# A change to a kernel

A Trainium2 kernel in raw Bass for eight cores. Each change is traced through the code before it is run; then its result is given, and at the end why.

## The inputs

From the reference program:

~~~python
kernel_name = 'mk_recurrent_d1_jaxref_2048_92a1a1'
def setup_inputs(seed: int = 0):
    np.random.seed(seed)
    _w = jnp.asarray
    def _L0_attn_setup():
        import jax, jax.numpy as jnp
        import numpy as np
        import math
        D_MODEL = 2048
        NUM_HEAD = 16
        HEAD_DIM = D_MODEL // NUM_HEAD
        def _trunc_normal(key, shape, std):
            return jax.random.truncated_normal(key, -3.0, 3.0, shape, dtype=jnp.float32) * std
        key = jax.random.key(seed)
        kx, kp, ko = jax.random.split(key, 3)
        b, s = (4, 2048)
        x = jax.random.normal(kx, (b, s, D_MODEL), dtype=jnp.float32)
        sigma_p = math.sqrt(2.0 / (D_MODEL + 3 * D_MODEL))
        w_project = _trunc_normal(kp, (3 * D_MODEL, D_MODEL), sigma_p)
        sigma_o = math.sqrt(2.0 / (D_MODEL + D_MODEL))
        w_out = _trunc_normal(ko, (D_MODEL, D_MODEL), sigma_o)
        return {'x': x, 'w_project': w_project, 'w_out': w_out}
    _L0_attn_in = _L0_attn_setup()
    def _L0_ffn_setup():
        import jax, jax.numpy as jnp
        import numpy as np
        ZERO_POINT = 128.0
        def _dequant(wq, scale):
            return (wq.astype(jnp.float32) - ZERO_POINT) * scale[:, None]
        key = jax.random.key(seed)
        ks = jax.random.split(key, 7)
        H, I = (2048, 8192)
        B, S = (2, 2048)
        hidden_state = jax.random.normal(ks[0], (B, S, H), dtype=jnp.float32)
        gate_w = jax.random.randint(ks[1], (I, H), 0, 256, dtype=jnp.int32)
        up_w = jax.random.randint(ks[2], (I, H), 0, 256, dtype=jnp.int32)
        down_w = jax.random.randint(ks[3], (H, I), 0, 256, dtype=jnp.int32)
        gate_scale = jax.random.uniform(ks[4], (I,), dtype=jnp.float32) * 0.02
        up_scale = jax.random.uniform(ks[5], (I,), dtype=jnp.float32) * 0.02
        down_scale = jax.random.uniform(ks[6], (H,), dtype=jnp.float32) * 0.02
        return {'hidden_state': hidden_state, 'gate_w': gate_w, 'gate_scale': gate_scale, 'up_w': up_w, 'up_scale': up_scale, 'down_w': down_w, 'down_scale': down_scale}
    _L0_ffn_in = _L0_ffn_setup()
    _d = {
        "L0_attn_x": _L0_attn_in["x"],
        "L0_attn_w_project": _L0_attn_in["w_project"],
        "L0_attn_w_out": _L0_attn_in["w_out"],
        "L0_ffn_gate_w": _L0_ffn_in["gate_w"],
        "L0_ffn_gate_scale": _L0_ffn_in["gate_scale"],
        "L0_ffn_up_w": _L0_ffn_in["up_w"],
        "L0_ffn_up_scale": _L0_ffn_in["up_scale"],
        "L0_ffn_down_w": _L0_ffn_in["down_w"],
        "L0_ffn_down_scale": _L0_ffn_in["down_scale"],
    }
    _x0 = _d["L0_attn_x"]
    _d["L0_attn_x"] = jax.random.normal(jax.random.fold_in(jax.random.key(seed), 1), (16, 2048, 2048), dtype=_x0.dtype)
    del _x0
    return _d
~~~

## The kernel

This version passes the check below. Parts that the changes do not touch are left out, as marked.

~~~python
import numpy as np
import ml_dtypes
from contextlib import ExitStack
import concourse.bass as bass
import concourse.mybir as mybir
from concourse.bass_utils import run_bass_kernel_spmd
F32 = mybir.dt.float32
BF16 = mybir.dt.bfloat16
I32 = mybir.dt.int32
AF = mybir.ActivationFunctionType
ALU = mybir.AluOpType
AX = mybir.AxisListType
bfloat16 = ml_dtypes.bfloat16
D = 2048
S = 2048
NH = 16
IFF = 8192
NCORE = 8
NSEQ = 2
DC = D // 128
ICN = IFF // 128
NT = S // 128
NG = NSEQ * NH
# ... lines 24 to 32 stand in the diff
KQ_SLOTS = (5, 7, 8, 10, 11, 12, 14, 15)
V_SLOTS = (0, 1, 2, 3, 4, 6, 9, 13)
LN_SLOTS = sorted([16 * gi for gi in range(1, 14)] + [16 * gi + 7 for gi in (11, 12, 13)])
def acc_uses_of_prologue():
    return [("K", 0, 0), ("Q", 0, 0)] + [("V", 0, tt) for tt in range(OPEN - 1)]
# ... lines 38 to 46 left out
def ln_slot(g):
    for k, first in enumerate(LN_SLOTS):
        if first <= g < first + 6:
            return NT + k, g - first
    return None, None
def acc_uses_of_slot(g):
    out = []
    if g < NSLOT:
# ... lines 55 to 61 left out
        elif gi + 1 < NG:
            if i in KQ_SLOTS:
                j = KQ_SLOTS.index(i)
                out.append(("KQ"[j % 2], gi + 1, j // 2))
            elif pair < NG // 2:
                out.append(("V", pair, (gi % 2) * 8 + V_SLOTS.index(i)))
# ... lines 68 to 70 left out
def pt_uses_of_slot(g):
# ... lines 72 to 74 left out
    u, at = ln_slot(g)
    if at in (4, 5):
        out.append(("L", u, at - 4))
# ... lines 78 to 81 left out
    ACC[use] = len(ACC)
PTU = {}
for use in [("L", tt, half) for tt in range(OPEN) for half in range(2)] + [
# ... lines 85 to 90 stand in the diff
    nc = bass.Bass("TRN2", target_bir_lowering=False, dynamic_dma_scratch_size=2048)
    x_in = nc.dram_tensor("x", [NSEQ, S, D], F32, kind="ExternalInput")
    xT_in = nc.dram_tensor("xT", [NSEQ, D, S], F32, kind="ExternalInput")
    wqk_in = nc.dram_tensor("wqk", [NH, 2, 128, D], F32, kind="ExternalInput")
    wv_in = nc.dram_tensor("wv", [NH // 2, 128, 2 * D], F32, kind="ExternalInput")
    wo_in = nc.dram_tensor("wo", [DC, 128, D], F32, kind="ExternalInput")
    wg_in = nc.dram_tensor("wg", [ICN, 128, D], I32, kind="ExternalInput")
    wu_in = nc.dram_tensor("wu", [ICN, 128, D], I32, kind="ExternalInput")
    wd_in = nc.dram_tensor("wd", [DC, 4, 128, D], I32, kind="ExternalInput")
    gs_in = nc.dram_tensor("gs", [128, ICN], F32, kind="ExternalInput")
    us_in = nc.dram_tensor("us", [128, ICN], F32, kind="ExternalInput")
    ds_in = nc.dram_tensor("ds", [128, DC], F32, kind="ExternalInput")
    mask_in = nc.dram_tensor("mask", [128, 128], BF16, kind="ExternalInput")
    ident_in = nc.dram_tensor("ident", [128, 128], BF16, kind="ExternalInput")
# ... lines 105 to 110 stand in the diff
    gs_sb = sb("gs_sb", [128, ICN], F32, c0)
    us_sb = sb("us_sb", [128, ICN], F32, c0 + 256)
    ds_sb = sb("ds_sb", [128, DC], F32, c0 + 512)
    mask_sb = sb("mask_sb", [128, 128], BF16, c0 + 576)
    ident_sb = sb("ident_sb", [128, 128], BF16, c0 + 832)
    c1 = c0 + 1088
    bnst = [sb(f"bnst{p}", [128, 24], F32, c1 + 96 * p) for p in range(2)]
    c2 = c1 + 192
    mv = [sb(f"mv{p}", [128, 2], F32, c2 + 32 * p) for p in range(2)]
    lnv = [sb(f"lnv{p}", [128, 1], F32, c2 + 64 + 32 * p) for p in range(2)]
    rstd = [sb(f"rstd{p}", [128, 1], F32, c2 + 128 + 32 * p) for p in range(2)]
    nmx = [sb(f"nmx{p}", [128, 1], F32, c2 + 192 + 32 * p) for p in range(2)]
    zs = [sb(f"zs{p}", [128, 1], F32, c2 + 256 + 32 * p) for p in range(2)]
    rz = [sb(f"rz{p}", [128, 1], F32, c2 + 320 + 32 * p) for p in range(2)]
    eps_sb = sb("eps_sb", [128, 1], F32, c2 + 384)
    X = c2 + 416
    xnT = sb("xnT", [128, NT, DC, 128], BF16, X)
    act_x = sb("act_x", [128, CH // 128, DC, 128], BF16, X)
    act_ao = sb("act_ao", [128, NH, CH], BF16, X)
    raw_i = [sb(f"raw_i{k}", [128, D], I32, X + 32768 + 8192 * k) for k in range(RAW)]
    raw_f = [sb(f"raw_f{k}", [128, D], F32, X + 32768 + 8192 * k) for k in range(RAW)]
    H = X + 65536
    h_all = sb("h_all", [128, ICN, CH], BF16, H)
    q_sb = [sb(f"q_sb{k}", [128, S], BF16, H + 4096 * k) for k in range(2)]
    k_sb = [sb(f"k_sb{k}", [128, S], BF16, H + 8192 + 4096 * k) for k in range(2)]
    v_sb = [sb(f"v_sb{k}", [128, NT, 256], BF16, at) for k, at in enumerate(
        (H + 16384, H + 24576, H + 131072 + 12288))]
    wqk_sb = [sb(f"wqk_sb{k}", [128, 2, DC, 128], BF16, H + 32768 + 8192 * k) for k in range(2)]
    wv_sb = [sb(f"wv_sb{k}", [128, DC, 256], BF16, H + 49152 + 8192 * k) for k in range(2)]
    B2 = H + 65536
    p_sb = [sb(f"p_sb{k}", [128, S], F32, B2 + 8192 * k) for k in range(2)]
    pn_sb = [sb(f"pn_sb{k}", [128, S], BF16, B2 + 16384 + 4096 * k) for k in range(2)]
    pT = [sb("pT_even", [128, 12, 512], BF16, B2 + 24576), sb("pT_odd", [128, 16, 512], BF16, B2 + 36864)]
    ao_st = [sb(f"ao_st{k}", [128, 512], BF16, B2 + 53248 + 1024 * k) for k in range(2)]
    F2 = H + 131072
# ... lines 146 to 159 stand in the diff
            return es.enter_context(nc.semaphore(name))
        ps = es.enter_context(nc.psum_tensor("ps", [128, 4096], F32))
        def s_psum(i, lo, hi):
            base = (i % 2) * 1024 if i < 8 else 0
            return ps[:, base + lo:base + hi]
        def pt_psum(r):
            b = 4 + r % 2
            return ps[:, b * 512:(b + 1) * 512].bitcast(BF16)
        def acc_psum(r, lo, hi):
            b = 6 + r % 2
            return ps[:, b * 512 + lo:b * 512 + hi]
        ident_ld, mask_ld, scale_ld = sem("ident_ld"), sem("mask_ld"), sem("scale_ld")
        xa_in = [sem(f"xa_in{k}") for k in range(3)]
        xb_in = sem("xb_in")
        xnd_out = sem("xnd_out")
        xnT_in = [sem(f"xnT_in{k}") for k in range(4)]
        wqk_in_done = [sem(f"wqk_ld{k}") for k in range(2)]
# ... lines 177 to 183 stand in the diff
        act_lnv, act_rstd, act_exp = sem("act_lnv"), sem("act_rstd"), sem("act_exp")
        act_pt, act_acc, act_silu = sem("act_pt"), sem("act_acc"), sem("act_silu")
        dve_eps, dve_bn, dve_mv, dve_xn = sem("dve_eps"), sem("dve_bn"), sem("dve_mv"), sem("dve_xn")
        dve_max, dve_rz, dve_pn, dve_pt = sem("dve_max"), sem("dve_rz"), sem("dve_pn"), sem("dve_pt")
# ... lines 188 to 204 stand in the diff
            eng.dma_start(out=xa0[1][:], in_=x_in[0][128:256, :]).then_inc(xa_in[1], 16)
            eng.dma_start(out=mask_sb[:], in_=mask_in.ap()).then_inc(mask_ld, 16)
            for tt in range(2, NT):
                if tt >= 3:
                    eng.wait_ge(dve_xn, tt - 2)
                eng.dma_start(out=xa0[tt % 3][:], in_=x_in[0][tt * 128:(tt + 1) * 128, :]).then_inc(xa_in[tt % 3], 16)
            eng.dma_start(out=gs_sb[:], in_=gs_in.ap()).then_inc(scale_ld, 16)
            eng.dma_start(out=us_sb[:], in_=us_in.ap()).then_inc(scale_ld, 16)
            eng.dma_start(out=ds_sb[:], in_=ds_in.ap()).then_inc(scale_ld, 16)
            for tt in range(NT):
# ... lines 215 to 259 stand in the diff
            def load_wqk(gi):
                if gi >= 2:
                    eng.wait_ge(pe_acc, ACC[("Q", gi - 2, 3)] + 1)
# ... lines 263 to 270 left out
            def store_xn(u):
                half0, half1 = PTU[("L", u, 0)], PTU[("L", u, 1)]
                for r in (half0, half1):
                    eng.wait_ge((act_pt, dve_pt)[r % 2], r // 2 + 1)
# ... lines 275 to 280 stand in the diff
                store_xn(u)
            load_wqk(1)
            load_wv(1)
            for g in range(NSLOT + 2):
# ... lines 285 to 289 left out
                for kind, b, _ in acc_uses_of_slot(g):
                    if kind == "AV":
                        eng.wait_ge(act_acc, ACC[("AV", b, 0)] + 1)
                        s, h, qg = b // 64, (b // 4) % NH, b % 4
                        eng.dma_start(out=aod[s, :, h, qg * 512:(qg + 1) * 512], in_=ao_st[b % 2][:]
                                      ).then_inc(ao_out[b % 2], 16)
                for kind, u, half in pt_uses_of_slot(g):
                    if kind == "L" and half == 1:
# ... lines 298 to 303 stand in the diff
                eng.dma_start(out=yT_out[q // 2, ot * 128:(ot + 1) * 128, (q % 2) * CH:(q % 2 + 1) * CH],
                              in_=xt_sb[n % 2][:]).then_inc(y_out[n % 2], 16)
        def vector_prog(eng):
# ... lines 307 to 314 left out
            def normalise(u, xt, xn):
                p = u % 2
                eng.wait_ge(act_rstd, u + 1)
                eng.tensor_scalar(xn[:], xt[:], mv[p][:, 0:1], rstd[p][:], ALU.subtract, ALU.mult).then_inc(dve_xn, 1)
            def evacuate_pt(use):
                kind, a, b = use
# ... lines 321 to 324 left out
                if kind == "P":
# ... lines 326 to 330 left out
                    dst = pT[blk % 2][:, 8 * b:8 * b + n, (i % 4) * 128:(i % 4 + 1) * 128]
                    eng.tensor_copy(dst, pt_psum(r)[:, 0:n * 128].rearrange("p (k t) -> p k t", t=128)
                                    ).then_inc(dve_pt, 1)
                else:
                    if a >= NT + 1:
                        eng.wait_ge(xnd_out, 16 * a)
# ... lines 337 to 350 stand in the diff
                bn_half(tt, xa0[tt % 3], 0)
                bn_half(tt, xa0[tt % 3], 1)
                bn_final(tt)
            def normalise_tile(tt):
                if tt >= 2:
                    eng.wait_ge(pe_pt, PTU[("L", tt - 2, 1)] + 1)
                normalise(tt, xa0[tt % 3], xn0[tt % 2])
            bn_tile(0)
            for tt in range(OPEN):
                bn_tile(tt + 1)
                normalise_tile(tt)
                if tt:
                    evacuate_pt(("L", tt - 1, 1))
            evacuate_pt(("L", OPEN - 1, 1))
            for g in range(NSLOT + 2):
                i = g % NT
                if g < NSLOT:
                    w = (i + 1) * 128
                    eng.wait_ge(pe_s, g + 1)
                    eng.reduce_max(nmx[g % 2][:], s_psum(i, 0, w), axis=AX.X, negate=True).then_inc(dve_max, 1)
                if 1 <= g <= NSLOT:
# ... lines 372 to 378 left out
                    eng.tensor_scalar(pn_sb[a % 2][:, 0:w], p_sb[a % 2][:, 0:w], rz[a % 2][:], None,
                                      ALU.mult, ALU.bypass).then_inc(dve_pn, 1)
                u, at = ln_slot(g)
                if at == 0:
                    eng.wait_ge(xb_in, 16 * (u - NT + 1))
                    bn_half(u, xa1, 0)
                if at == 1:
                    bn_half(u, xa1, 1)
                    bn_final(u)
                if at == 3:
# ... lines 389 to 398 left out
                if g == NSLOT - 12:
                    convert(0)
                if g == NSLOT - 9:
                    convert(1)
                if g == NSLOT - 6:
                    convert(2)
# ... lines 405 to 433 stand in the diff
                eng.wait_ge(dve_mv, u + 1)
                eng.activation(lnv[p][:], mv[p][:, 1:2], AF.Ln, bias=eps_sb[:]).then_inc(act_lnv, 1)
                eng.wait_ge(act_lnv, u + 1)
                eng.activation(rstd[p][:], lnv[p][:], AF.Exp, scale=-0.5).then_inc(act_rstd, 1)
            def evacuate_pt(use):
                kind, a, b = use
# ... lines 440 to 443 left out
                if kind == "P":
# ... lines 445 to 449 left out
                    dst = pT[blk % 2][:, 8 * b:8 * b + n, (i % 4) * 128:(i % 4 + 1) * 128]
                    eng.activation(dst, pt_psum(r)[:, 0:n * 128].rearrange("p (k t) -> p k t", t=128),
                                   AF.Copy).then_inc(act_pt, 1)
                else:
                    if a >= NT + 1:
                        eng.wait_ge(xnd_out, 16 * a)
                    dst = xnT[:, a, 8 * b:8 * b + 8, :] if a < NT else xs1[:, 8 * b:8 * b + 8, :]
                    eng.activation(dst, pt_psum(r).rearrange("p (k t) -> p k t", t=128), AF.Copy).then_inc(act_pt, 1)
            def evacuate_acc(use):
                kind, a, b = use
                r = ACC[use]
                eng.wait_ge(pe_acc, r + 1)
                if kind == "V":
                    if a >= 3:
                        eng.wait_ge(pe_acc, ACC[("AV", (2 * a - 5) * 4 + 3, 0)] + 1)
                    eng.activation(v_sb[a % 3][:, b, :], acc_psum(r, 0, 256), AF.Copy).then_inc(act_acc, 1)
                elif kind == "K":
                    eng.activation(k_sb[a % 2][:, b * 512:(b + 1) * 512], acc_psum(r, 0, 512), AF.Copy
                                   ).then_inc(act_acc, 1)
                elif kind == "Q":
                    eng.activation(q_sb[a % 2][:, b * 512:(b + 1) * 512], acc_psum(r, 0, 512), AF.Copy,
                                   scale=SM_SCALE).then_inc(act_acc, 1)
                else:
                    if a >= 2:
                        eng.wait_ge(ao_out[a % 2], 16 * (a // 2))
                    eng.activation(ao_st[a % 2][:], acc_psum(r, 0, 512), AF.Copy).then_inc(act_acc, 1)
            eng.wait_ge(dve_eps, 1)
            inv_std(0)
            for tt in range(OPEN):
                inv_std(tt + 1)
                evacuate_pt(("L", tt, 0))
            for use in acc_uses_of_prologue():
                evacuate_acc(use)
            for g in range(NSLOT + 2):
# ... lines 484 to 495 left out
                u, at = ln_slot(g)
                if at == 2:
                    inv_std(u)
                for use in pt_uses_of_opening(g):
                    evacuate_pt(use)
                for use in acc_uses_of_opening(g):
                    evacuate_acc(use)
# ... lines 503 to 526 stand in the diff
                if r >= 2:
                    eng.wait_ge((act_pt, dve_pt)[r % 2], r // 2)
                for k in range(n):
                    mm = eng.transpose(pt_psum(r)[:, k * 128:(k + 1) * 128],
                                       src[:, (first + k) * 128:(first + k + 1) * 128], ident_sb[:])
                mm.then_inc(pe_pt, 1)
# ... lines 533 to 535 left out
            def project(use):
                kind, a, b = use
                r = ACC[use]
                acc_free(r)
                s = (2 * a if kind == "V" else a) // NH
                if s == 0:
                    last = ("L", b if kind == "V" else 4 * b + 3, 1)
# ... lines 543 to 546 left out
                else:
                    eng.wait_ge(xnT_in[b // 4 if kind == "V" else b], 64)
                if kind == "V":
                    eng.wait_ge(wv_in_done[a % 2], 16 * (a // 2 + 1))
                    for dc in range(DC):
                        mm = eng.matmul(acc_psum(r, 0, 256), xnT[:, b, dc, :], wv_sb[a % 2][:, dc, :],
                                        start=(dc == 0), stop=(dc == DC - 1))
                else:
                    eng.wait_ge(wqk_in_done[a % 2], 32 * (a // 2 + 1))
                    for dc in range(DC):
                        mm = eng.matmul(acc_psum(r, 0, 512).rearrange("p (a t) -> p a t", t=128),
                                        wqk_sb[a % 2][:, "QK".index(kind), dc, :], xnT[:, 4 * b:4 * b + 4, dc, :],
                                        start=(dc == 0), stop=(dc == DC - 1))
                mm.then_inc(pe_acc, 1)
            def weighted_sum(blk):
# ... lines 562 to 573 left out
                for kb in range(4 * qg + 4):
                    lo = max(0, kb - 4 * qg) * 128
                    mm = eng.matmul(acc_psum(r, lo, 512), v[:, kb, off:off + 128], pT[blk % 2][:, kb, lo:512],
                                    start=(kb == 0), stop=(kb == 4 * qg + 3))
                mm.then_inc(pe_acc, 1)
# ... lines 579 to 593 left out
            def turn_tile(tt):
                eng.wait_ge(dve_xn, tt + 1)
                transposes(("L", tt, 0), xn0[tt % 2], 0, 8)
                transposes(("L", tt, 1), xn0[tt % 2], 8, 8)
            for tt in range(OPEN):
                turn_tile(tt)
            for use in acc_uses_of_prologue():
                project(use)
            for g in range(NSLOT + 2):
                if g < NSLOT:
                    scores(g)
                for use in pt_uses_of_slot(g):
                    kind, a, b = use
                    if kind == "P":
# ... lines 608 to 620 left out
                    project(use)
            eng.wait_ge(act_exp, NSLOT)
            eng.wait_ge(act_acc, len(ACC))
# ... lines 624 to 638 stand in the diff
                            eng.wait_ge(dve_wb, u + 1)
                            for dc in range(DC):
# ... lines 641 to 664 stand in the diff
                            for c in range(16):
# ... lines 666 to 672 stand in the diff
        with nc.Block() as block:
            @block.sync
            def _(eng):
# ... lines 676 to 689 left out
def kernel(L0_attn_x, L0_attn_w_project, L0_attn_w_out, L0_ffn_gate_w,
# ... lines 691 to 699 left out
    wg = np.asarray(L0_ffn_gate_w, dtype=np.int32).reshape(ICN, 128, DC, 128)
    wg = np.ascontiguousarray(wg.transpose(0, 3, 2, 1).reshape(ICN, 128, D))
    wu = np.asarray(L0_ffn_up_w, dtype=np.int32).reshape(ICN, 128, DC, 128)
    wu = np.ascontiguousarray(wu.transpose(0, 3, 2, 1).reshape(ICN, 128, D))
    wd = np.asarray(L0_ffn_down_w, dtype=np.int32).reshape(DC, 128, 4, 16, 128)
    wd = np.ascontiguousarray(wd.transpose(0, 2, 4, 3, 1).reshape(DC, 4, 128, D))
    gs = np.ascontiguousarray(np.asarray(L0_ffn_gate_scale, dtype=np.float32).reshape(ICN, 128).T)
# ... lines 707 to 718 left out
~~~

## The check

Each version is built for the chip and then run in the instruction-level simulator with its race detector on. The run must end, and the outputs must be finite and agree with the reference within bounds. A version can fail by a data race, a semaphore race, a deadlock, NaN or inf, wrong values, a read of memory that it has not written, or a refusal by the build. The simulator fills memory that was never written with NaN and refuses most reads of bytes that still belong to an earlier tile.

## Change 1, to the kernel above

~~~diff
--- before.py
+++ after.py
@@ -24,9 +24,23 @@
 NSLOT = NG * NT
 CH = 1024
 NCH = NSEQ * S // CH
-UNITS = 2 * ICN + 5 * DC
+GU = 2 * ICN
+DOWN = 5 * DC
+STEPS = ICN + DC
 RAW = 3
 WB = 4
+WB0 = 6
+NM = 7
+CWS = 8
+FAST = ICN
+CW_CHUNK = FAST * NM
+AX_OF = (4, 5, 6, 1, 0, 2, 3)
+UNIT_OF = [(0, w) for w in range(GU + DOWN)] + [(q, GU + w) for q in range(1, NCH) for w in range(DOWN)]
+BASE = [UNIT_OF.index((q, GU)) for q in range(NCH)]
+XC_ITEMS = [(q, j, mi) for q in range(1, NCH) for j in range(4) for mi in range(NM)]
+XC_SLOT = {}
+for n, item in enumerate(XC_ITEMS):
+    XC_SLOT[(32, 256, 288)[n // 28] + n % 28] = item
 SM_SCALE = 1.0 / float(np.sqrt(128))
 LN_EPS = 1e-5
 OPEN = 4
@@ -85,6 +99,19 @@
         u for g in range(NSLOT + 2) for u in pt_uses_of_slot(g) + pt_uses_of_opening(g)]:
     PTU[use] = len(PTU)
 LAST_PROJECTION = max(ACC[("V", NG // 2 - 1, 15)], ACC[("Q", NG - 1, 3)])
+def set_count(q, step):
+    if q == 0:
+        return step + 1
+    return STEPS + (q - 1) * DC + step - FAST + 1
+def silu_count(q, step):
+    return step + 1 if q == 0 else STEPS + (q - 1) * DC + step - FAST + 1
+def wb_slot(u):
+    q, w = UNIT_OF[u]
+    return w % WB0 if w < GU else (w - GU) % WB
+def xc_counts(q):
+    items = [it for it in XC_ITEMS if it[0] <= q]
+    plain = sum(it[2] in (3, 5) for it in items)
+    return len(items) - plain, plain
 def pt_evacs(r):
     return (r + 2) // 2, (r + 1) // 2
 def build_nc():
@@ -105,6 +132,8 @@
     yT_out = nc.dram_tensor("yT", [NSEQ, D, S], F32, kind="ExternalOutput")
     xnd = nc.dram_tensor("xnd", [NSEQ, NT, 128, D], BF16, kind="Internal")
     aod = nc.dram_tensor("aod", [NSEQ, 128, NH, S], BF16, kind="Internal")
+    cwd = nc.dram_tensor("cwd", [FAST // 2, 2, NM, 128, 1024], BF16, kind="Internal")
+    xcd = nc.dram_tensor("xcd", [NCH - 1, NM, 128, 4, 1024], BF16, kind="Internal")
     def sb(name, shape, dtype, off):
         return nc.alloc_sbuf_tensor_at(name, shape, dtype, offset=off)
     c0 = 3072
@@ -146,14 +175,24 @@
     xa0 = [sb(f"xa0_{k}", [128, D], F32, at) for k, at in enumerate((F2, F2 + 12288, B2 + 36864 + 8192))]
     xn0 = [sb(f"xn0_{k}", [128, D], BF16, at) for k, at in enumerate((F2 + 8192, B2 + 55296))]
     silu_sb = sb("silu_sb", [128, CH], BF16, F2)
-    g_sb = sb("g_sb", [128, CH], F32, F2 + 2048)
-    xt_sb = [sb(f"xt_sb{k}", [128, CH], F32, F2 + 6144 + 4096 * k) for k in range(2)]
-    wb = [sb(f"wb{k}", [128, DC, 128], BF16, (X + 57344 + 4096 * k) if k < 2 else (F2 + 14336 + 4096 * (k - 2)))
-          for k in range(WB)]
+    sg_sb = sb("sg_sb", [128, 2, CH], BF16, F2)
+    wb_at = [X + 57344, X + 61440, F2 + 4096, F2 + 8192, F2 + 12288, F2 + 16384]
+    wb = [sb(f"wb{k}", [128, DC, 128], BF16, at) for k, at in enumerate(wb_at)]
+    cw = [sb(f"cw{k}", [128, 8, 128], BF16, wb_at[k // 2] + 2048 * (k % 2)) for k in range(CWS)]
+    ax = [sb(f"ax{k}", [128, 4, 8, 128], BF16, X + 8192 * k) for k in range(NM)]
+    g_sb = sb("g_sb", [128, CH], F32, F2 + 12288)
+    xt_sb = [sb(f"xt_sb{k}", [128, CH], F32, F2 + 16384 + 4096 * k) for k in range(2)]
+    cst = [sb(f"cst{k}", [128, 8, 128], BF16, F2 + 20480 + 2048 * k) for k in range(2)]
+    w_sb = sb("w_sb", [128, 512], F32, F2 + 12288)
+    w2_sb = sb("w2_sb", [128, 512], F32, F2 + 14336)
+    s1_sb = sb("s1_sb", [128, 512], F32, F2 + 16384)
+    s3_sb = sb("s3_sb", [128, 512], F32, F2 + 18432)
+    s4_sb = sb("s4_sb", [128, 512], F32, F2 + 24576)
+    xst = [sb(f"xst{k}", [128, 8, 128], BF16, B2 + 59392 + 2048 * k) for k in range(2)]
     xa1 = sb("xa1", [128, D], F32, F2)
     xn1 = sb("xn1", [128, D], BF16, F2 + 8192)
     xs1 = sb("xs1", [128, DC, 128], BF16, B2 + 55296)
-    assert B2 + 55296 + 4096 <= F2 and F2 + 22528 <= 229344, F2 + 22528
+    assert B2 + 63488 <= F2 and F2 + 26624 <= 229344, F2 + 26624
     es = ExitStack()
     with es:
         def sem(name):
@@ -177,7 +216,15 @@
         wv_in_done = [sem(f"wv_ld{k}") for k in range(2)]
         ao_out = [sem(f"ao_out{k}") for k in range(2)]
         raw_in = [sem(f"raw_in{k}") for k in range(RAW)]
-        act_in = sem("act_in")
+        act_in, ao_in = sem("act_in"), sem("ao_in")
+        ax_in = [sem(f"ax_in{k}") for k in range(NM)]
+        cw_in = [sem(f"cw_in{k}") for k in range(CWS)]
+        xst_out = [sem(f"xst_out{k}") for k in range(2)]
+        cst_out = [sem(f"cst_out{k}") for k in range(2)]
+        xplain_out, cplain_out = sem("xplain_out"), sem("cplain_out")
+        pool_x, pool_w = sem("pool_x"), sem("pool_w")
+        pe_cw, act_s, act_sq = sem("pe_cw"), sem("act_s"), sem("act_sq")
+        dve_w, dve_c, dve_h = sem("dve_w"), sem("dve_c"), sem("dve_h")
         xt_in = [sem(f"xt_in{k}") for k in range(2)]
         y_out = [sem(f"y_out{k}") for k in range(2)]
         pe_s, pe_pt, pe_acc, pe_unit = sem("pe_s"), sem("pe_pt"), sem("pe_acc"), sem("pe_unit")
@@ -188,17 +235,25 @@
         dve_wb, dve_set, dve_y = sem("dve_wb"), sem("dve_set"), sem("dve_y")
         def unit_of_step(q, step):
             if step < ICN:
-                return q * UNITS + 2 * step, 2
-            return q * UNITS + 2 * ICN + 5 * (step - ICN), 5
+                return 2 * step
+            return BASE[q] + 5 * (step - ICN)
         def unit_source(u):
-            w = u % UNITS
-            if w < 2 * ICN:
+            w = UNIT_OF[u][1]
+            if w < GU:
                 return (wg_in, wu_in)[w % 2][w // 2], False
-            ot, part = (w - 2 * ICN) // 5, (w - 2 * ICN) % 5
+            ot, part = (w - GU) // 5, (w - GU) % 5
             order = (4, 0, 1, 2, 3) if ot == DC - 1 else (0, 1, 2, 3, 4)
             if order[part] == 4:
                 return wo_in[ot], True
             return wd_in[ot, order[part]], False
+        def product(f, mi):
+            b = (NM * f + mi) % 8
+            return ps[:, b * 512:(b + 1) * 512]
+        def quad_read(eng, f, k):
+            if f % 2:
+                eng.wait_ge(act_sq, 4 * (f // 2) + k)
+            elif f:
+                eng.wait_ge(dve_h, 4 * (f // 2 - 1) + k)
         def sync_prog(eng):
             eng.dma_start(out=ident_sb[:], in_=ident_in.ap()).then_inc(ident_ld, 16)
             eng.dma_start(out=xa0[0][:], in_=x_in[0][0:128, :]).then_inc(xa_in[0], 16)
@@ -215,45 +270,87 @@
                 eng.wait_ge(dve_xn, NT + tt)
                 eng.dma_start(out=xa1[:], in_=x_in[1][tt * 128:(tt + 1) * 128, :]).then_inc(xb_in, 16)
             eng.wait_ge(xnd_out, 16 * 2 * NT)
+            eng.wait_ge(pool_x, xc_counts(1)[0])
+            eng.wait_ge(xplain_out, 16 * xc_counts(1)[1])
             for tt in range(NT):
                 if tt % 4 == 0:
                     eng.wait_ge(pe_acc, ACC[("Q", NH - 1, tt // 4)] + 1)
                 eng.dma_start(out=xnT[:, tt], in_=xnd[1, tt].rearrange("p (c t) -> p c t", c=DC)
                               ).then_inc(xnT_in[tt // 4], 16)
             eng.wait_ge(pe_acc, LAST_PROJECTION + 1)
-            def load_act_x(q):
-                for tt in range(CH // 128):
-                    eng.dma_start(out=act_x[:, tt],
-                                  in_=xnd[q // 2, (q % 2) * 8 + tt].rearrange("p (c t) -> p c t", c=DC)
-                                  ).then_inc(act_in, 16)
             def load_xt(n):
                 q, ot = n // DC, n % DC
                 if n >= 2:
                     eng.wait_ge(y_out[n % 2], 16 * (n // 2))
+                if ot < 2 and q:
+                    eng.wait_ge(dve_h, 4 * (FAST // 2) * q)
+                if n < 2:
+                    eng.wait_ge(pe_unit, GU)
+                    eng.wait_ge(pool_w, 10 * (ICN // 2))
+                    eng.wait_ge(cplain_out, 16 * 4 * (ICN // 2))
+                    for k in range(2):
+                        eng.wait_ge(cst_out[k], 16 * 5 * (ICN // 2))
                 eng.dma_start(out=xt_sb[n % 2][:],
                               in_=xT_in[q // 2, ot * 128:(ot + 1) * 128, (q % 2) * CH:(q % 2 + 1) * CH]
                               ).then_inc(xt_in[n % 2], 16)
-            load_act_x(0)
-            for u in range(NCH * UNITS):
-                q, w = u // UNITS, u % UNITS
-                if w == 2 * ICN + 7:
-                    eng.wait_ge(pe_unit, q * UNITS + 2 * ICN)
+            def load_ao(q):
+                if q == 0:
+                    eng.wait_ge(pe_unit, GU)
                     for k in range(2):
                         eng.wait_ge(ao_out[k], 16 * 2 * NG)
-                    for k in range(8):
-                        eng.dma_start(out=act_ao[:, 2 * k:2 * k + 2, :],
-                                      in_=aod[q // 2, :, 2 * k:2 * k + 2, (q % 2) * CH:(q % 2 + 1) * CH]
-                                      ).then_inc(act_in, 16)
-                if w >= 2 * ICN and (w - 2 * ICN) % 5 == 2:
-                    load_xt(q * DC + (w - 2 * ICN) // 5)
-                if q and w == 2:
-                    eng.wait_ge(pe_unit, q * UNITS - 4)
-                    load_act_x(q)
+                else:
+                    eng.wait_ge(pe_cw, CW_CHUNK * q)
+                for k in range(8):
+                    eng.dma_start(out=act_ao[:, 2 * k:2 * k + 2, :],
+                                  in_=aod[q // 2, :, 2 * k:2 * k + 2, (q % 2) * CH:(q % 2 + 1) * CH]
+                                  ).then_inc(ao_in, 16)
+            def load_unit(u):
+                q, w = UNIT_OF[u]
                 if u >= RAW:
                     eng.wait_ge(dve_wb, u - RAW + 1)
+                if q and w < GU + RAW:
+                    eng.wait_ge(pe_cw, CW_CHUNK * q - 4)
                 src, is_float = unit_source(u)
                 dst = (raw_f if is_float else raw_i)[u % RAW]
                 eng.dma_start(out=dst[:], in_=src).then_inc(raw_in[u % RAW], 16)
+            def load_down(q):
+                for v in range(DOWN):
+                    if v == 7:
+                        load_ao(q)
+                    if v % 5 == 3:
+                        load_xt(q * DC + v // 5)
+                    load_unit(BASE[q] + v)
+            def load_fast(q):
+                end = BASE[q - 1] + DOWN
+                for mi in range(NM):
+                    a = AX_OF[mi]
+                    if a >= 4:
+                        eng.wait_ge(dve_wb, max(u for u in range(end - RAW, end) if u % RAW == a - 4) + 1)
+                    else:
+                        eng.wait_ge(pe_unit, end - 4)
+                    eng.dma_start(out=ax[a][:].rearrange("p t c j -> p (t c j)"),
+                                  in_=xcd[q - 1, mi].rearrange("p t f -> p (t f)")).then_inc(ax_in[a], 16)
+                for k in range(CW_CHUNK):
+                    c = (q - 1) * CW_CHUNK + k
+                    if k < CWS:
+                        eng.wait_ge(pe_unit, end - WB + k // 2 + 1)
+                    else:
+                        eng.wait_ge(pe_cw, c - CWS + 1)
+                    eng.dma_start(out=cw[k % CWS][:].rearrange("p c j -> p (c j)"),
+                                  in_=cwd[k // (2 * NM), k // NM % 2, k % NM]).then_inc(cw_in[k % CWS], 16)
+            eng.wait_ge(pool_x, xc_counts(NCH - 1)[0])
+            eng.wait_ge(xplain_out, 16 * xc_counts(NCH - 1)[1])
+            for tt in range(CH // 128):
+                eng.dma_start(out=act_x[:, tt], in_=xnd[0, tt].rearrange("p (c t) -> p c t", c=DC)
+                              ).then_inc(act_in, 16)
+            for u in range(GU):
+                load_unit(u)
+            load_down(0)
+            for k in range(2):
+                eng.wait_ge(xst_out[k], 16 * xc_counts(NCH - 1)[0] // 2)
+            for q in range(1, NCH):
+                load_fast(q)
+                load_down(q)
             for k in range(2):
                 eng.wait_ge(y_out[k], 16 * NCH * DC // 2)
         def gpsimd_prog(eng):
@@ -275,6 +372,44 @@
                 src = xnT[:, u] if u < NT else xs1[:]
                 eng.dma_start(out=xnd[u // NT, u % NT].rearrange("p (c t) -> p c t", c=DC), in_=src
                               ).then_inc(xnd_out, 16)
+            def combine_x(q, j, mi):
+                n = XC_ITEMS.index((q, j, mi))
+                if q == 2 and j == 0 and mi == 0:
+                    for k in range(4):
+                        eng.wait_ge(xnT_in[k], 64)
+                first = (q % 2) * 8 + j
+                lo0, hi0 = xnT[:, first, 0:8, :], xnT[:, first, 8:16, :]
+                lo1, hi1 = xnT[:, first + 4, 0:8, :], xnT[:, first + 4, 8:16, :]
+                dst = xcd[q - 1, mi, :, j].rearrange("p (c t) -> p c t", c=8)
+                if mi in (3, 5):
+                    eng.dma_start(out=dst, in_=lo0 if mi == 3 else hi1).then_inc(xplain_out, 16)
+                    return
+                a, b, op = ((hi0, lo0, ALU.subtract), (lo1, hi1, ALU.subtract), (lo0, hi1, ALU.add),
+                            None, (lo0, lo1, ALU.add), None, (hi0, hi1, ALU.add))[mi]
+                done = sum(it[2] not in (3, 5) for it in XC_ITEMS[:n])
+                if done >= 2:
+                    eng.wait_ge(xst_out[done % 2], 16 * (done // 2))
+                eng.tensor_tensor(xst[done % 2][:], a, b, op).then_inc(pool_x, 1)
+                eng.wait_ge(pool_x, done + 1)
+                eng.dma_start(out=dst, in_=xst[done % 2][:]).then_inc(xst_out[done % 2], 16)
+            def combine_w(t, part):
+                u0, u1 = 4 * t + part, 4 * t + 2 + part
+                eng.wait_ge(dve_wb, u1 + 1)
+                lo0, hi0 = wb[u0 % WB0][:, 0:8, :], wb[u0 % WB0][:, 8:16, :]
+                lo1, hi1 = wb[u1 % WB0][:, 0:8, :], wb[u1 % WB0][:, 8:16, :]
+                for mi in range(NM):
+                    dst = cwd[t, part, mi].rearrange("p (c j) -> p c j", c=8)
+                    if mi < 2:
+                        eng.dma_start(out=dst, in_=hi1 if mi == 0 else lo0).then_inc(cplain_out, 16)
+                        continue
+                    a, b, op = (None, None, (lo0, hi1, ALU.add), (lo1, hi1, ALU.add), (lo1, lo0, ALU.subtract),
+                                (lo0, hi0, ALU.add), (hi0, hi1, ALU.subtract))[mi]
+                    done = 10 * t + 5 * part + mi - 2
+                    if done >= 2:
+                        eng.wait_ge(cst_out[done % 2], 16 * (done // 2))
+                    eng.tensor_tensor(cst[done % 2][:], a, b, op).then_inc(pool_w, 1)
+                    eng.wait_ge(pool_w, done + 1)
+                    eng.dma_start(out=dst, in_=cst[done % 2][:]).then_inc(cst_out[done % 2], 16)
             load_wqk(0)
             load_wv(0)
             for u in range(OPEN):
@@ -298,6 +433,11 @@
                         store_xn(u)
                 if g + OPEN < NT:
                     store_xn(g + OPEN)
+                if g in XC_SLOT:
+                    combine_x(*XC_SLOT[g])
+            for t in range(ICN // 2):
+                for part in range(2):
+                    combine_w(t, part)
             for n in range(NCH * DC):
                 q, ot = n // DC, n % DC
                 eng.wait_ge(dve_y, n + 1)
@@ -337,14 +477,72 @@
                     dst = xnT[:, a, 8 * b:8 * b + 8, :] if a < NT else xs1[:, 8 * b:8 * b + 8, :]
                     eng.tensor_copy(dst, pt_psum(r).rearrange("p (k t) -> p k t", t=128)).then_inc(dve_pt, 1)
             def convert(u):
-                if u >= WB:
-                    eng.wait_ge(pe_unit, u - WB + 1)
+                q, w = UNIT_OF[u]
+                if q and w < GU + WB:
+                    eng.wait_ge(pe_cw, CW_CHUNK * q - CWS + 2 * (w - GU) + 2)
+                else:
+                    used = [x for x in range(max(0, u - WB0), u) if wb_slot(x) == wb_slot(u)]
+                    if used:
+                        eng.wait_ge(pe_unit, used[-1] + 1)
+                        if used[-1] < GU:
+                            t, up = used[-1] // 4, used[-1] % 2
+                            eng.wait_ge(pool_w, 10 * t + 5 + 5 * up)
+                            eng.wait_ge(cplain_out, 16 * (4 * t + 2 + 2 * up))
                 eng.wait_ge(raw_in[u % RAW], 16 * (u // RAW + 1))
-                dst = wb[u % WB][:].rearrange("p c j -> p (c j)")
+                dst = wb[wb_slot(u)][:].rearrange("p c j -> p (c j)")
                 if unit_source(u)[1]:
                     eng.tensor_copy(dst, raw_f[u % RAW][:]).then_inc(dve_wb, 1)
                 else:
                     eng.tensor_scalar(dst, raw_i[u % RAW][:], -128.0, None, ALU.add, ALU.bypass).then_inc(dve_wb, 1)
+            def plain_product(ic):
+                eng.wait_ge(act_silu, ic + 1)
+                eng.wait_ge(pe_unit, 2 * ic + 2)
+                base = (ic % 2) * 2048 + 1024
+                eng.scalar_tensor_tensor(h_all[:, ic, :], ps[:, base:base + 1024], us_sb[:, ic:ic + 1],
+                                         silu_sb[:], ALU.mult, ALU.mult).then_inc(dve_set, 1)
+            def down_product(q, ot):
+                m, n = q * STEPS + ICN + ot, q * DC + ot
+                base = (m % 2) * 2048 + 1024
+                eng.wait_ge(act_silu, silu_count(q, ICN + ot))
+                eng.wait_ge(pe_unit, BASE[q] + 5 * ot + 5)
+                eng.tensor_tensor(g_sb[:], g_sb[:], ps[:, base:base + 1024], ALU.mult).then_inc(dve_set, 1)
+                eng.wait_ge(dve_set, set_count(q, ICN + ot))
+                eng.wait_ge(xt_in[n % 2], 16 * (n // 2 + 1))
+                eng.tensor_tensor(xt_sb[n % 2][:], xt_sb[n % 2][:], g_sb[:], ALU.add).then_inc(dve_y, 1)
+            def fast_quads(q, step):
+                f = (q - 1) * FAST + step
+                if step == 0:
+                    eng.wait_ge(dve_y, q * DC)
+                eng.wait_ge(act_s, 3 * f + 3)
+                quad_read(eng, f, 4)
+                eng.tensor_tensor(w_sb[:], s1_sb[:], s4_sb[:], ALU.add).then_inc(dve_w, 1)
+                eng.tensor_tensor(w2_sb[:], s1_sb[:], s3_sb[:], ALU.add).then_inc(dve_w, 1)
+                eng.wait_ge(dve_w, 2 * f + 2)
+                def up_product(row, col, src, c):
+                    if step % 2:
+                        ic = step - 1 + row
+                        eng.wait_ge(dve_c, c)
+                        if row and not col:
+                            eng.wait_ge(act_sq, 4 * (f // 2) + 4)
+                        eng.scalar_tensor_tensor(
+                            h_all[:, ic, col * 512:(col + 1) * 512], src[:], us_sb[:, ic:ic + 1],
+                            sg_sb[:, row, col * 512:(col + 1) * 512], ALU.mult, ALU.mult).then_inc(dve_h, 1)
+                eng.wait_ge(pe_cw, NM * f + 4)
+                eng.tensor_tensor(s4_sb[:], s4_sb[:], product(f, 3), ALU.add).then_inc(dve_c, 1)
+                eng.tensor_tensor(w2_sb[:], w2_sb[:], product(f, 3), ALU.subtract).then_inc(dve_c, 1)
+                up_product(1, 0, s4_sb, 6 * f + 1)
+                eng.wait_ge(pe_cw, NM * f + 5)
+                eng.wait_ge(dve_c, 6 * f + 2)
+                eng.tensor_tensor(w2_sb[:], w2_sb[:], product(f, 4), ALU.add).then_inc(dve_c, 1)
+                eng.wait_ge(pe_cw, NM * f + 6)
+                eng.tensor_tensor(s3_sb[:], s3_sb[:], product(f, 5), ALU.add).then_inc(dve_c, 1)
+                eng.tensor_tensor(w_sb[:], w_sb[:], product(f, 5), ALU.subtract).then_inc(dve_c, 1)
+                up_product(1, 1, w2_sb, 6 * f + 3)
+                up_product(0, 1, s3_sb, 6 * f + 4)
+                eng.wait_ge(pe_cw, NM * f + 7)
+                eng.wait_ge(dve_c, 6 * f + 5)
+                eng.tensor_tensor(w_sb[:], w_sb[:], product(f, 6), ALU.add).then_inc(dve_c, 1)
+                up_product(0, 0, w_sb, 6 * f + 6)
             eng.memset(eps_sb[:], LN_EPS).then_inc(dve_eps, 1)
             def bn_tile(tt):
                 eng.wait_ge(xa_in[tt % 3], 16 * (tt // 3 + 1))
@@ -405,29 +603,25 @@
             eng.wait_ge(scale_ld, 48)
             for k in range(2):
                 eng.wait_ge(ao_out[k], 16 * 2 * NG)
-            for v in range(NCH * UNITS + 1):
-                q, w = (v - 1) // UNITS, (v - 1) % UNITS
-                if v and w < 2 * ICN and w % 2 == 1:
-                    ic = w // 2
-                    m = q * (ICN + DC) + ic
-                    eng.wait_ge(act_silu, m + 1)
-                    eng.wait_ge(pe_unit, v)
-                    base = (m % 2) * 2048 + 1024
-                    eng.scalar_tensor_tensor(h_all[:, ic, :], ps[:, base:base + 1024], us_sb[:, ic:ic + 1],
-                                             silu_sb[:], ALU.mult, ALU.mult).then_inc(dve_set, 1)
-                if v and w >= 2 * ICN and (w - 2 * ICN) % 5 == 4:
-                    ot = (w - 2 * ICN) // 5
-                    m = q * (ICN + DC) + ICN + ot
-                    n = q * DC + ot
-                    base = (m % 2) * 2048 + 1024
-                    eng.wait_ge(act_silu, m + 1)
-                    eng.wait_ge(pe_unit, v)
-                    eng.tensor_tensor(g_sb[:], g_sb[:], ps[:, base:base + 1024], ALU.mult).then_inc(dve_set, 1)
-                    eng.wait_ge(dve_set, m + 1)
-                    eng.wait_ge(xt_in[n % 2], 16 * (n // 2 + 1))
-                    eng.tensor_tensor(xt_sb[n % 2][:], xt_sb[n % 2][:], g_sb[:], ALU.add).then_inc(dve_y, 1)
-                if v + 3 < NCH * UNITS and v < NCH * UNITS:
+            for k in range(2):
+                eng.wait_ge(xst_out[k], 16 * xc_counts(NCH - 1)[0] // 2)
+            for v in range(GU + DOWN + 1):
+                if v and v <= GU and v % 2 == 0:
+                    plain_product(v // 2 - 1)
+                if v > GU and (v - GU) % 5 == 0:
+                    down_product(0, (v - GU) // 5 - 1)
+                if v + 3 < GU + DOWN:
                     convert(v + 3)
+            for q in range(1, NCH):
+                for step in range(FAST):
+                    fast_quads(q, step)
+                for v in range(3):
+                    convert(BASE[q] + v)
+                for v in range(DOWN + 1):
+                    if v and v % 5 == 0:
+                        down_product(q, v // 5 - 1)
+                    if v + 3 < DOWN:
+                        convert(BASE[q] + v + 3)
         def scalar_prog(eng):
             def inv_std(u):
                 p = u % 2
@@ -503,24 +697,55 @@
                 if g + OPEN + 1 < NT:
                     inv_std(g + OPEN + 1)
             eng.wait_ge(scale_ld, 48)
+            def fast_copies(q, step):
+                f = (q - 1) * FAST + step
+                eng.wait_ge(pe_cw, NM * f + 1)
+                quad_read(eng, f, 1)
+                eng.activation(s4_sb[:], product(f, 0), AF.Copy).then_inc(act_s, 1)
+                eng.wait_ge(pe_cw, NM * f + 2)
+                quad_read(eng, f, 3)
+                if step == 0:
+                    eng.wait_ge(y_out[0], 16 * q * DC // 2)
+                eng.activation(s3_sb[:], product(f, 1), AF.Copy).then_inc(act_s, 1)
+                eng.wait_ge(pe_cw, NM * f + 3)
+                if f:
+                    eng.wait_ge(dve_w, 2 * f)
+                eng.activation(s1_sb[:], product(f, 2), AF.Copy).then_inc(act_s, 1)
+            def fast_silu(q, step):
+                f = (q - 1) * FAST + step
+                if f:
+                    eng.wait_ge(dve_h, 4 * (f // 2))
+                for k, (row, col, src, c) in enumerate(((1, 0, s4_sb, 1), (1, 1, w2_sb, 3),
+                                                        (0, 1, s3_sb, 4), (0, 0, w_sb, 6))):
+                    eng.wait_ge(dve_c, 6 * f + c)
+                    eng.activation(sg_sb[:, row, col * 512:(col + 1) * 512], src[:], AF.Silu,
+                                   scale=gs_sb[:, step + row:step + row + 1]).then_inc(act_sq, 1)
             for q in range(NCH):
-                for step in range(ICN + DC):
-                    m = q * (ICN + DC) + step
+                for step in range(STEPS):
+                    m = q * STEPS + step
                     base = (m % 2) * 2048
-                    u0, n = unit_of_step(q, step)
-                    if m:
-                        eng.wait_ge(dve_set, m)
-                    if step < ICN:
-                        eng.wait_ge(pe_unit, u0 + 1)
+                    if step >= ICN:
+                        ot = step - ICN
+                        eng.wait_ge(pe_unit, BASE[q] + 5 * ot + (5 if ot == DC - 1 else 4))
+                        if ot:
+                            eng.wait_ge(dve_y, q * DC + ot)
+                        else:
+                            eng.wait_ge(pool_w, 10 * (ICN // 2))
+                            eng.wait_ge(cplain_out, 16 * 4 * (ICN // 2))
+                            if q:
+                                eng.wait_ge(dve_h, 4 * (FAST // 2) * q)
+                        eng.activation(g_sb[:], ps[:, base:base + 1024], AF.Silu, scale=ds_sb[:, ot:ot + 1]
+                                       ).then_inc(act_silu, 1)
+                    elif q == 0:
+                        eng.wait_ge(pe_unit, 2 * step + 1)
+                        if step:
+                            eng.wait_ge(dve_set, step)
                         eng.activation(silu_sb[:], ps[:, base:base + 1024], AF.Silu, scale=gs_sb[:, step:step + 1]
                                        ).then_inc(act_silu, 1)
                     else:
-                        ot = step - ICN
-                        eng.wait_ge(pe_unit, u0 + (5 if ot == DC - 1 else 4))
-                        if q * DC + ot:
-                            eng.wait_ge(dve_y, q * DC + ot)
-                        eng.activation(g_sb[:], ps[:, base:base + 1024], AF.Silu, scale=ds_sb[:, ot:ot + 1]
-                                       ).then_inc(act_silu, 1)
+                        fast_copies(q, step)
+                        if step % 2 == 0:
+                            fast_silu(q, step)
         def tensor_prog(eng):
             def transposes(use, src, first, n):
                 r = PTU[use]
@@ -624,15 +849,46 @@
             na, nd = pt_evacs(len(PTU) - 1)
             eng.wait_ge(act_pt, na)
             eng.wait_ge(dve_pt, nd)
+            def product_read(f, mi):
+                if mi < 3:
+                    eng.wait_ge(act_s, 3 * f + mi + 1)
+                else:
+                    eng.wait_ge(dve_c, 6 * f + (2, 3, 5, 6)[mi - 3])
+            def set_free(q, step):
+                if q and step in (FAST, FAST + 1):
+                    for c in range(CW_CHUNK * q - 8, CW_CHUNK * q):
+                        if (c % 8) // 4 == step - FAST:
+                            product_read(c // NM, c % NM)
+                elif q * STEPS + step >= 2:
+                    before = q * STEPS + step - 2
+                    eng.wait_ge(dve_set, set_count(before // STEPS, before % STEPS))
+            def fast_products(q, step):
+                f = (q - 1) * FAST + step
+                for mi in range(NM):
+                    c = NM * f + mi
+                    k = NM * step + mi
+                    if k < 8:
+                        eng.wait_ge(dve_set, set_count(q - 1, STEPS - 2 + k // 4))
+                    else:
+                        product_read((c - 8) // NM, (c - 8) % NM)
+                    if step == 0:
+                        eng.wait_ge(ax_in[AX_OF[mi]], 16 * q)
+                    eng.wait_ge(cw_in[c % CWS], 16 * (c // CWS + 1))
+                    for dc in range(8):
+                        mm = eng.matmul(product(f, mi).rearrange("p (a t) -> p a t", t=128), cw[c % CWS][:, dc, :],
+                                        ax[AX_OF[mi]][:, :, dc, :], start=(dc == 0), stop=(dc == 7))
+                    mm.then_inc(pe_cw, 1)
             for q in range(NCH):
-                for step in range(ICN + DC):
-                    m = q * (ICN + DC) + step
+                for step in range(STEPS):
+                    m = q * STEPS + step
                     base = (m % 2) * 2048
-                    u0, n = unit_of_step(q, step)
-                    if m >= 2:
-                        eng.wait_ge(dve_set, m - 1)
+                    if step < FAST and q:
+                        fast_products(q, step)
+                        continue
+                    set_free(q, step)
+                    u0 = unit_of_step(q, step)
                     if step == 0:
-                        eng.wait_ge(act_in, 256 * q + 128)
+                        eng.wait_ge(act_in, 128)
                     if step < ICN:
                         for part in range(2):
                             u = u0 + part
@@ -641,24 +897,27 @@
                                 for j in range(2):
                                     lo = base + part * 1024 + j * 512
                                     mm = eng.matmul(ps[:, lo:lo + 512].rearrange("p (a t) -> p a t", t=128),
-                                                    wb[u % WB][:, dc, :], act_x[:, 4 * j:4 * j + 4, dc, :],
+                                                    wb[wb_slot(u)][:, dc, :], act_x[:, 4 * j:4 * j + 4, dc, :],
                                                     start=(dc == 0), stop=(dc == DC - 1))
                             mm.then_inc(pe_unit, 1)
                         continue
                     ot = step - ICN
                     order = (4, 0, 1, 2, 3) if ot == DC - 1 else (0, 1, 2, 3, 4)
-                    if ot == 0:
-                        eng.wait_ge(dve_set, q * (ICN + DC) + ICN)
                     for pos, part in enumerate(order):
                         u = u0 + pos
                         eng.wait_ge(dve_wb, u + 1)
+                        if ot == 0 and part == 3:
+                            if q:
+                                eng.wait_ge(dve_h, 4 * (FAST // 2) * q)
+                            else:
+                                eng.wait_ge(dve_set, ICN)
                         if part == 4:
                             if ot == 0:
-                                eng.wait_ge(act_in, 256 * (q + 1))
+                                eng.wait_ge(ao_in, 128 * (q + 1))
                             for hh in range(NH):
                                 for j in range(2):
                                     lo = base + 1024 + j * 512
-                                    mm = eng.matmul(ps[:, lo:lo + 512], wb[u % WB][:, hh, :],
+                                    mm = eng.matmul(ps[:, lo:lo + 512], wb[wb_slot(u)][:, hh, :],
                                                     act_ao[:, hh, j * 512:(j + 1) * 512],
                                                     start=(hh == 0), stop=(hh == NH - 1))
                         else:
@@ -666,7 +925,7 @@
                                 for j in range(2):
                                     lo = base + j * 512
                                     ic = part * 16 + c
-                                    mm = eng.matmul(ps[:, lo:lo + 512], wb[u % WB][:, c, :],
+                                    mm = eng.matmul(ps[:, lo:lo + 512], wb[wb_slot(u)][:, c, :],
                                                     h_all[:, ic, j * 512:(j + 1) * 512],
                                                     start=(ic == 0), stop=(ic == ICN - 1))
                         mm.then_inc(pe_unit, 1)
~~~

### Trace

1. Hunks in order.
- Constants: WB0=6 weight slots, NM=7 products, CWS=8, `UNIT_OF`, `BASE`, `XC_SLOT`, counting helpers.
- DRAM `cwd`, `xcd`.
- SBUF: six `wb`, eight `cw` over `wb[0..3]`, seven `ax` over X..X+57344, moved `g_sb` and `xt_sb`, new `cst`, `xst`, `w_sb`, `w2_sb`, `s1_sb`, `s3_sb`, `s4_sb`, `sg_sb`.
- About 30 semaphores, among them `cplain_out`, `xplain_out`, `cst_out[2]`, `xst_out[2]`, `cw_in[8]`, `ax_in[7]`.
- sync: `load_unit`, `load_down`, `load_fast`, `load_ao`, `load_xt`.
- gpsimd: `combine_x`, `combine_w`.
- vector: `convert` waits, `fast_quads`. scalar: `fast_copies`, `fast_silu`. tensor: `fast_products` over all 8 banks.

2. Space. c0=3072, c2=4352, X=4768, H=70304, F2=201376. F2+26624=228000, under 229344 by 1344 bytes. `xst` ends at B2+63488, before F2 at B2+65536. Both asserts hold.

3. Algebra. Weight rows 0 and 1 give A11=lo0, A12=hi0, A21=lo1, A22=hi1; x gives B11=lo0, B21=hi0, B12=lo1, B22=hi1. Products 0..6 are A22(B21-B11), A11(B12-B22), (A11+A22)(B11+B22), (A21+A22)B11, (A21-A11)(B11+B12), (A11+A12)B22, (A12-A22)(B21+B22). `s4+p3` is C21, `s1+s3-p3+p4` is C22, `s3+p5` is C12, `s1+s4-p5+p6` is C11. This is Strassen's scheme. Combined weights are integers within ±256, exact in bf16; combined x takes one more bf16 rounding. Values look sound.

4. `combine_x`. For q=1 it reads `xnT` tiles 8..15 at g=32..59; Pool itself waited on their evacuations in `store_xn`. Does the reload of `xnT` for sequence 1 overtake those reads? sync waits `pool_x` 20 and `xplain_out` 128 first. Can later plain stores meet that 128? The q=2 stores come after `eng.wait_ge(xnT_in[k], 64)`, and those loads follow the sync wait, so only eight plain stores can exist by then. The `xst_out` pair is one semaphore per slot, with one DMA in flight in each. Before chunk 0, sync waits for all 24 plain stores and `pool_x` 60, and DVE waits `xst_out` 480 per slot before `h_all` covers `xst`.

5. PSUM in the fast part. c=7f+mi uses bank c%8; 448 is a multiple of 8, so each chunk starts at bank 0. For k<8 PE waits for the last two down steps (`dve_set` 79 and 80 for q=1). For k>=8 it waits for the reader of c-8: `act_s` for mi<3, `dve_c` 6f+(2,3,5,6) after that, which matches the six `dve_c` increments. Returning to down steps, `set_free` checks c=448q-8..-5 for banks 0-3 and -4..-1 for banks 4-7. Each bank has its wait.

6. Fast SBUF temporaries. `s4` at f odd waits `act_sq` 4(f//2)+1; at f even it waits `dve_h` 4(f//2-1)+1. Both sequences run s4, w2, s3, w, so k=1,3,4 are the right ordinals. `s1` waits `dve_w` 2f. `sg_sb` at even f waits `dve_h` 4(f//2). `s3` over `xt_sb[0]` waits `y_out[0]` 128q at step 0, and `s1` follows it on ACT. `w_sb` over `g_sb` waits `dve_y` 16q. The reverse direction has `dve_h` 128q in both `load_xt` and the first down SiLU. Each operation has at most one PSUM input.

7. `cw` and `ax`. The first eight `cw` loads wait `pe_unit` end-4+k//2+1, which frees down slots 0..3; later ones wait `pe_cw` c-7. `ax[4..6]` wait for DVE's last raw reads; the others wait `pe_unit` end-4, after the final act_ao unit end-5, since ot=15 runs part 4 first. Going back, raw loads wait `pe_cw` 448q-4 and `load_ao` waits 448q. `cwd` is complete because `load_xt(0)` waited for the totals of `cplain_out` and `cst_out`.

8. `convert` in chunk 0, slot reuse. For u=130 the window 124..129 holds no slot 2, so `used` is empty although unit 122 used that slot. DVE's preceding `convert(128)` already waited `pe_unit` 127, `pool_w` 315 and `cplain_out` 16*126, thresholds above unit 122's. The gap has no consequence by itself, provided those waits mean what they count.

9. Do they? In `combine_w`, mi 0 and 1 send slices of `wb` directly: `eng.dma_start(out=dst, in_=hi1 if mi == 0 else lo0).then_inc(cplain_out, 16)`. All 128 such DMAs share one semaphore. `convert` protects the slot by `eng.wait_ge(cplain_out, 16 * (4 * t + 2 + 2 * up))`, an intermediate total.

10. First trip. u=6 has used[-1]=0, so t=0 and up=0: `pe_unit` 1, `pool_w` 5, `cplain_out` 32. The 32 is meant for the two (t=0, part 0) DMAs, one reading `wb[2]` high and one reading `wb[0]` low. After its fifth combination Pool enters part 1, needing only `dve_wb` 4, which `convert(3)` supplied before `convert(6)`. It issues two more `cplain_out` DMAs, reading `wb[3]` and `wb[1]`. Pool has no wait on `cplain_out` at all.

11. Could something on Pool force the first two to finish earlier? Its waits there, besides `dve_wb`, are `pool_w`, which counts its own combinations, and `cst_out[done % 2]`, which concerns `cst` stores, different DMAs. The Trainium skill's DMA page states that two DMAs through the same engine or queue are not ordered in completion, and that two DMAs in flight sharing a semaphore can let a 16·(k+1) wait pass early. So 32 can be reached with part 1's increments while the `wb[0]` read is unfinished, and `convert(6)` then overwrites `wb[0]`. The wait has several possible sets of increments.

12. Middle and last trips. u=66 gives x=60, t=15, up=0, threshold 16*62, while (15,1) needs only `dve_wb` 64, satisfied by the conversion of unit 63. u=128 gives x=126, threshold 16*126 of 128, with (31,1) possibly in flight. The pattern recurs throughout. The threshold equals every increment issued only at the total of 2048.

13. Deadlock. Up to u=127 `convert(u)` needs Pool's (t, part) for x=u-6, and for u=128 and 129 for x=u-2, which needs units through at most 4t+3, all below u. `load_xt(0)` stalls sync after raw loads 128..130 until Pool finishes, and Pool needs only units through 127. No cycle appears.

14. Weighing. Algebra, banks, temporaries and counts agree. The printed fault is `cplain_out`: one semaphore for overlapping DMAs, waited at intermediate values, while other overlapping streams have a semaphore per slot (`raw_in`, `cst_out`, `xst_out`, `cw_in`). The possible overwrite of `wb` is its consequence; the ambiguous wait comes first, at `convert(6)`. The forecast is a semaphore race, with some chance that the detector treats one Pool queue's DMAs as ordered.

Verdict before the run: it fails with a semaphore race (chance of passing: 24 in 100).

### Result

The version passed the check. It also gave the right result on a Trainium2 chip.

## Why change 1 passed

A near version failed with a data race:

~~~text
RaceCondition: Single-core race (core 0)
WRITE(xt_sb0_121) without proper synchronization with prior op READ(wb5_104) which is PE instruction #20130, but this WRITE is only synchronized with PE instructions through #20096. The current op is SDMA packets on HWDGE queue of SP (qSPDynamicHW) engines 0,1,2,3,4,5,6,7,8,9,10,11,12,13,14,15 (#192 on engine 0).
Prior Instruction I-49092 :  PE Matmult out=[dt.float32@ps_set+1536:[[4096, 128], [1, 512]]] in=[dt.bfloat16@act_x_64_set+8192:[[16384, 128], [2048, 4], [1, 128]], dt.bfloat16@wb5_104_set:[[2048, 128], [1, 128]]] start_tensor_calc=True stop_tensor_calc=False tile_size=(128, 128) tile_position=(0, 0) 
[cut]
~~~

From that version to this one:

~~~diff
--- before.py
+++ after.py
@@ -286,4 +286,5 @@
                     eng.wait_ge(dve_h, 4 * (FAST // 2) * q)
                 if n < 2:
+                    eng.wait_ge(pe_unit, GU)
                     eng.wait_ge(pool_w, 10 * (ICN // 2))
                     eng.wait_ge(cplain_out, 16 * 4 * (ICN // 2))
~~~

The easiest break is the first `xt_sb` load. `xt_sb[0]` and `wb[5]` both start at F2+16384. The last gate/up unit in slot 5 is unit 125. `load_down(0)` calls `load_xt(0)` at v=3, before `load_ao` at v=7, so `load_ao`'s own `eng.wait_ge(pe_unit, GU)` comes too late.

The present line in `load_xt` closes this: `eng.wait_ge(pe_unit, GU)` requires 128 finished units. The near version lacked only that line, and its message names the SP DMA's write of `xt_sb0` against a PE read of `wb5`.

The Pool waits could not replace it. `combine_w` needs only converted weights (`dve_wb`), so Pool can finish while PE still reads `wb[5]`. Without the line, the sync queue's knowledge of PE comes through DVE: `plain_product(61)` waits `pe_unit` 124 before `convert(127)`, which load 130 awaits.

The message's gap fits: 20130 - 20096 = 34, the 32 matmuls of unit 124 plus the first two of unit 125, so the read named is unit 125's second matmul. Output offset 1536 agrees (ic=62, second half, j=1). The unit number is inferred; the buffers are named by the message. The rule, from code and message, is that an overlay's writer must be ordered after every earlier reader.

The trace in hindsight. Step 11 went wrong: "different DMAs" was taken to mean that `cst_out` waits prove nothing about plain stores. In each part the two plain stores precede the first `cst` store, and `eng.wait_ge(cst_out[done % 2], 16 * (done // 2))`, two combinations later in that same part, awaits it. These 128-partition Pool DMAs use all 16 engines. By the Trainium skill's DMA page, each engine's increment lands only after that engine's earlier writes. Part 0's plain stores are therefore complete before part 1's are issued, and 32 has only one set of increments.

Step 11 cited that page's shared-semaphore hazard without checking that both groups could be in flight. Steps 12 and 14 inherit the error; what step 10 states about the counts and the issue order is right. The pass agrees with this reading; the detector's own rule is not printed.

No step compared the first `xt_sb[0]` write with PE's reads of `wb[5]`. Step 6 covered only the later chunks, and step 13 took the Pool waits as the whole stall.

To carry over. When weight buffers are overlaid with later buffers, check the first overwrite against every engine that reads the old bytes. Before calling intermediate counts of a shared DMA semaphore ambiguous, check whether a full wait on a later same-queue DMA over the same 16 engines already separates the groups.
